# A change to a kernel

A Trainium2 kernel in raw Bass. Each change is traced through the code before it is run; then its result is given, and at the end why.

## The inputs

From the reference program:

~~~python
kernel_name = 'mk_xattn_ffn_d1_seqx_r4_6cc75c'
~~~

The reference program's inputs, by name, type and shape:

~~~text
x: float32 [4, 512, 512]
ctx_2048: float32 [4, 1601, 512]
L0_xattn_q_w: float32 [512, 512]
L0_xattn_q_b: float32 [512]
L0_xattn_k_w: float32 [512, 512]
L0_xattn_k_b: float32 [512]
L0_xattn_v_w: float32 [512, 512]
L0_xattn_v_b: float32 [512]
L0_xattn_k_img_w: float32 [512, 512]
L0_xattn_k_img_b: float32 [512]
L0_xattn_v_img_w: float32 [512, 512]
L0_xattn_v_img_b: float32 [512]
L0_xattn_o_w: float32 [512, 512]
L0_xattn_o_b: float32 [512]
L0_xattn_norm_q_w: float32 [512]
L0_xattn_norm_k_w: float32 [512]
L0_xattn_norm_k_img_w: float32 [512]
L0_ffn_router_w: float32 [32, 512]
L0_ffn_e_bias: float32 [32]
L0_ffn_W_gate: float32 [32, 512, 256]
L0_ffn_W_up: float32 [32, 512, 256]
L0_ffn_W_down: float32 [32, 256, 512]
L0_ffn_shared_gate: float32 [512, 512]
L0_ffn_shared_up: float32 [512, 512]
L0_ffn_shared_down: float32 [512, 512]
~~~

## The kernel

This version passes the check below. Parts that the changes do not touch are left out, as marked.

~~~python
from contextlib import ExitStack
import numpy as np
import concourse.bass as bass
from concourse import mybir
ALU = mybir.AluOpType
ACT = mybir.ActivationFunctionType
F32 = mybir.dt.float32
F16 = mybir.dt.float16
U32 = mybir.dt.uint32
P = 128
BASE = 16512
B, L, D = 4, 512, 512
T = B * L
NC = D // P
HEADS, HD = 16, 32
NG = HEADS // 4
# ... lines 17 to 22 left out
QT = L // P
# ... lines 24 to 42 left out
E, TOPK, CAP, I = 32, 4, 80, 256
GRP, TOPG = 8, 3
NT = T // P
I2 = 512
NI = I2 // P
TROW = D + E
DUMMY = P
# ... lines 50 to 54 left out
SG, SU, SD = range(3)
# ... lines 56 to 73 left out
        self.ident = at("ident", 202 * KB_, [P, P], F16)
# ... lines 75 to 84 left out
        self.swt = [self.sg, self.su, self.sd]
# ... lines 86 to 88 left out
        self.x1s = [at(f"x1s{i}", o * KB_, [P, 4, D], F32) for i, o in enumerate((74, 82, 90, 100))]
        self.hs = at("hs", 182 * KB_, [P, 2, NI, D], F16)
# ... lines 91 to 105 left out
        self.before = at("before", 73 * KB_ + 512, [P, P], F16)
# ... lines 107 to 124 left out
def attention_program(nc, m, d, x1_dram, x2_dram, table, out):
    with ExitStack() as ctx:
        def event(name):
            return ctx.enter_context(nc.semaphore(name))
        wts, keys, vals, quer, attn, nums, work = (
            m.wts, m.keys, m.vals, m.quer, m.attn, m.nums, m.work)
        sel, mxrow, vec, raw, hl0, rcp, ident = (
# ... lines 132 to 134 left out
        swt, sstage, x2t = m.swt, m.sstage, m.x2t
        ps = ctx.enter_context(nc.psum_tensor("ps", [P, 8, 512], F32))
# ... lines 137 to 146 left out
        xs = [halves(11), halves(19)]
# ... lines 148 to 165 left out
        st6, mv, rs, rs2 = small[:, 6:12], small[:, 12:14], small[:, 14:15], small[:, 15:16]
# ... lines 167 to 173 left out
        NUM, DEN, TURN, XTURN = 6, 7, 4, 5
# ... lines 175 to 199 left out
        n_norm, n_hi, n_lo, n_turn, n_out = (event("n_norm"), event("n_hi"), event("n_lo"), event("n_turn"),
                                             event("n_out"))
        s_tab, s_x2 = [event("s_tab0"), event("s_tab1")], [event("s_x20"), event("s_x21")]
# ... lines 203 to 208 left out
        def upto(eng, sem, n):
            if n > 0:
                eng.wait_ge(sem, n)
# ... lines 212 to 234 left out
        def _(sp):
# ... lines 236 to 241 left out
            def load_x(bb, b):
                sp.dma_start(xraw, d["x"][b * L:(b + 1) * L, :].rearrange("(j p) n -> p j n", p=P)).then_inc(s_x, 16)
# ... lines 244 to 248 left out
            def residual(q, b, j):
                if j >= 2:
                    sp.wait_ge(n_norm, xn(q, j - 2))
                upto(sp, s_st[j % 2], 16 * ((q * QT + j) // 2))
                sp.dma_start(xres[j % 2], d["x"][b * L + j * P:b * L + (j + 1) * P, :]).then_inc(s_xres[j % 2], 16)
            def store(q, b, j):
                sp.wait_ge(o_out, xn(q, j))
                sp.dma_start(x1_dram[b * L + j * P:b * L + (j + 1) * P, :], xres[j % 2]).then_inc(s_st[j % 2], 16)
            def store_norm(q, b, j):
                sp.wait_ge(n_norm, xn(q, j))
                sp.dma_start(table[b * L + j * P:b * L + (j + 1) * P, 0:D], xn2[j % 2]).then_inc(s_tab[j % 2], 16)
            def store_turned(q, b, j):
                sp.wait_ge(n_out, xn(q, j))
                sp.dma_start(x2_dram[b * L + j * P:b * L + (j + 1) * P, :], x2st[j % 2]).then_inc(s_x2[j % 2], 16)
            def load_turned(b):
                sp.dma_start(x2t[b][:, :, :, :, :].rearrange("p j a c k -> p j (a c k)"),
                             x2_dram[b * L:(b + 1) * L, :].rearrange("(j p) n -> p j n", p=P)).then_inc(s_xt, 16)
            def one_pass(p):
# ... lines 267 to 278 left out
                for bb, b in passes(p):
# ... lines 280 to 283 left out
                    for i in range(SLOTS):
# ... lines 285 to 296 left out
                        if bb == 0 and i == 6:
                            sp.wait_ge(s_z0, 2)
                            zero = mxrow[:, :, :].rearrange("p g q -> p (g q)").bitcast(F32)
                            sp.dma_start(table[T:T + DUMMY, :], zero[:, 0:TROW]).then_inc(s_zero, 16)
# ... lines 301 to 324 left out
                for j in range(2):
                    for sem in (s_st, s_tab, s_x2):
# ... lines 327 to 338 left out
        def _(pool):
            pool.memset(ident[:, :], 0.0).then_inc(s_i0, 1)
# ... lines 341 to 346 left out
            def key_scale(bb, i):
                pool.wait_ge(k_sq, slot(bb, i))
                pool.tensor_scalar(rtmp, ssq[i % 2], 1.0 / D, 1e-6, ALU.mult, ALU.add).then_inc(k_var, 1)
# ... lines 350 to 352 left out
            def x_scale(bb, j):
                pool.wait_ge(x_mv, xn(bb, j))
                pool.tensor_scalar(rs2, mv[:, 1:2], 1.0, 1e-5, ALU.mult, ALU.add).then_inc(x_var, 1)
                pool.wait_ge(x_var, xn(bb, j))
                pool.tensor_tensor(rs, rs2, mhalf, ALU.pow).then_inc(x_rs, 1)
            def out_scale(q, j):
                pool.wait_ge(n_mv, xn(q, j))
                pool.tensor_scalar(rs2n, mvn[j % 2][:, 1:2], 1.0, 1e-5, ALU.mult, ALU.add).then_inc(n_var, 1)
# ... lines 361 to 384 left out
        def _(act):
# ... lines 386 to 388 left out
            def ctx_high(bb, k):
                act.wait_ge(s_raw[k % 2], 16 * loads(bb, k))
                upto(act, v_mm, kvn(bb, k) - 3 if k >= 3 else 0)
                act.copy(hl[k % 3][:, 0, :], raw[:, k % 2, :]).then_inc(c_hi, 1)
# ... lines 393 to 399 left out
            def key_high(bb, i):
                act.wait_ge(k_norm, slot(bb, i))
                upto(act, k_turn, slot(bb, i) - 2 if i >= 2 else 0)
                act.copy(stack[i % 2][:, 0, :], kraw[i % 2]).then_inc(k_hi, 1)
# ... lines 404 to 407 left out
            def x_high(bb, j):
                act.wait_ge(x_norm, xn(bb, j))
                upto(act, x_turn, xn(bb, j) - 2 if j >= 2 else 0)
                act.copy(xs[j % 2][:, 0, :], xnorm).then_inc(x_hi, 1)
            def x_store(bb, j):
                act.wait_ge(x_turn, xn(bb, j))
                act.copy(xt[:, j, :], xturned).then_inc(x_out, 1)
            def out_high(q, g):
                act.wait_ge(a_at, gn(q, g))
                act.copy(attn[:, g, 0, :], nums[:, g, 0, :]).then_inc(a_hi, 1)
            def norm_high(q, j):
                act.wait_ge(n_norm, xn(q, j))
                upto(act, n_turn, xn(q, j) - 2)
                act.copy(xs2[j % 2][:, 0, :], xn2[j % 2]).then_inc(n_hi, 1)
            def norm_store(q, j):
                act.wait_ge(n_turn, xn(q, j))
                upto(act, s_x2[j % 2], 16 * ((q * QT + j) // 2))
                act.copy(x2st[j % 2], ps[:, 7 - j % 2, :].bitcast(F16)).then_inc(n_out, 1)
# ... lines 426 to 460 left out
            def exponentials(bb, b):
                if b > 0:
                    for j in range(2):
                        for sem in (s_st, s_tab, s_x2):
# ... lines 465 to 497 left out
        def _(dve):
            def weight_low(p, w):
                dve.wait_ge(w_hi, 6 * p + W_ORDER.index(w) + 1)
                dve.scalar_tensor_tensor(wts[:, w, 1, :], wstage[w], WS, wts[:, w, 0, :], ALU.mult,
                                         ALU.subtract).then_inc(w_lo, 1)
            def ctx_low(bb, k):
                dve.wait_ge(c_hi, kvn(bb, k))
                dve.tensor_tensor(hl[k % 3][:, 1, :], raw[:, k % 2, :], hl[k % 3][:, 0, :],
                                  ALU.subtract).then_inc(c_lo, 1)
# ... lines 507 to 534 left out
            def key_low(bb, i):
                dve.wait_ge(k_hi, slot(bb, i))
                dve.tensor_tensor(stack[i % 2][:, 1, :], kraw[i % 2], stack[i % 2][:, 0, :],
                                  ALU.subtract).then_inc(k_lo, 1)
# ... lines 539 to 547 left out
            def x_stats(bb, j):
# ... lines 549 to 552 left out
                dve.bn_aggr(mv, st6).then_inc(x_mv, 1)
            def x_normed(bb, j):
                dve.wait_ge(x_rs, xn(bb, j))
                dve.tensor_scalar(xnorm, xraw[:, j, :], mv[:, 0:1], rs, ALU.subtract, ALU.mult).then_inc(x_norm, 1)
            def x_low(bb, j):
                dve.wait_ge(x_hi, xn(bb, j))
                dve.tensor_tensor(xs[j % 2][:, 1, :], xnorm, xs[j % 2][:, 0, :], ALU.subtract).then_inc(x_lo, 1)
            def weigh(q, g):
                dve.wait_ge(a_sel, gn(q, g))
                dve.tensor_tensor(nums[:, g, 1, :], nums[:, g, 1, :], ps[:, NUM, :], ALU.mult).then_inc(a_mi, 1)
                dve.tensor_tensor(nums[:, g, 0, :], nums[:, g, 0, :], ps[:, DEN, :], ALU.mult).then_inc(a_mt, 1)
# ... lines 564 to 567 left out
            def out_low(q, g):
                dve.wait_ge(a_hi, gn(q, g))
                dve.tensor_tensor(attn[:, g, 1, :], nums[:, g, 0, :], attn[:, g, 0, :], ALU.subtract).then_inc(a_lo, 1)
# ... lines 571 to 580 left out
            def out_norm(q, j):
                dve.wait_ge(n_rs, xn(q, j))
                upto(dve, s_tab[j % 2], 16 * ((q * QT + j) // 2))
                dve.tensor_scalar(xn2[j % 2], xres[j % 2], mvn[j % 2][:, 0:1], rsn[j % 2], ALU.subtract,
                                  ALU.mult).then_inc(n_norm, 1)
            def norm_low(q, j):
                dve.wait_ge(n_hi, xn(q, j))
                dve.tensor_tensor(xs2[j % 2][:, 1, :], xn2[j % 2], xs2[j % 2][:, 0, :], ALU.subtract).then_inc(n_lo, 1)
            def ffn_weight(p, i):
                dve.wait_ge(s_fw[i], 16 * (p + 1))
                dve.tensor_scalar(swt[i][:, 0, :], sstage[i][:, :], WS, None, ALU.mult).then_inc(f_whi, 1)
                dve.wait_ge(f_whi, 3 * p + i + 1)
                dve.scalar_tensor_tensor(swt[i][:, 1, :], sstage[i][:, :], WS, swt[i][:, 0, :], ALU.mult,
                                         ALU.subtract).then_inc(f_wlo, 1)
# ... lines 595 to 683 left out
            def maxima(bb):
# ... lines 685 to 698 left out
                for g in range(NG):
                    dve.tensor_scalar(mh[:, g, :, :, 0:2], mx[:, g, :, :, :].rearrange("p h t s -> p t h s"),
                                      -1.0 / SHIFT, None, ALU.mult).then_inc(m_neg, 1)
                dve.wait_ge(m_turn, bb - B + 1)
                dve.tensor_copy(mxrow[:, :, :].rearrange("p g q -> p (g q)"),
                                ps[:, 0:2, :].rearrange("p a n -> p (a n)").bitcast(F16)).then_inc(m_row, 1)
# ... lines 705 to 731 left out
            dve.tensor_scalar(chk[:, 1, :], chk[:, 1, :], 1.0 / SAFE, ODD, ALU.is_lt, ALU.mult).then_inc(f_chk, 1)
# ... lines 733 to 742 left out
        def _(pe):
            PARTS = ((0, 0), (0, 1), (1, 0))
            def product(out, lhs, w, cols=slice(0, P)):
                steps = [(c, a, z) for c in range(NC) for a, z in PARTS]
                for k, (c, a, z) in enumerate(steps):
                    mm = pe.matmul(out, lhs(a, c)[:, cols], wts[:, w, z, c * D:(c + 1) * D],
                                   start=(k == 0), stop=(k == len(steps) - 1))
                return mm
            def mixed(bank, lhs, wt, wi):
                steps = [(c, a, z) for c in range(NC) for a, z in PARTS]
                for k, (c, a, z) in enumerate(steps):
                    for lo, hi, w in ((0, SPLIT, wt), (SPLIT, P, wi)):
                        mm = pe.matmul(ps[lo:hi, bank, :], lhs(a, c)[:, lo:hi], wts[:, w, z, c * D:(c + 1) * D],
# ... lines 756 to 759 left out
            def key(bb, i):
# ... lines 761 to 767 left out
                if i in Q_AT:
# ... lines 769 to 772 left out
                    product(ps[:, bank, :], lambda a, c: xt[:, j, a * D + c * P:a * D + (c + 1) * P], WQ).then_inc(k_mm, 1)
# ... lines 774 to 780 left out
                else:
                    product(ps[:, bank, :], ctx_lhs(k), WK if k > 2 else WKI).then_inc(k_mm, 1)
            def value(bb, k):
# ... lines 784 to 790 left out
                else:
                    if bb % B == 0 and k == 0:
                        pe.wait_ge(w_lo, 6 * (bb // B) + 2)
                    product(ps[:, bank, :], ctx_lhs(k), WV if k > 2 else WVI).then_inc(v_mm, 1)
# ... lines 795 to 802 left out
            def turn_x(bb, j):
# ... lines 804 to 806 left out
                for a in range(2):
                    for c in range(NC):
                        tr = pe.transpose(xturned[:, (a * NC + c) * P:(a * NC + c + 1) * P],
                                          xs[j % 2][:, a, c * P:(c + 1) * P], ident[:, :])
                tr.then_inc(x_turn, 1)
            def spread(bb, q, g):
# ... lines 813 to 817 left out
                for t, bank in ((1, NUM), (0, DEN)):
                    mm = pe.matmul(ps[:, bank, :], sel[:, g, t, :], rcp[:, :], start=True, stop=True)
                mm.then_inc(a_sel, 1)
            def output(q, j):
# ... lines 822 to 829 left out
                if j == 3:
                    pe.wait_ge(n_out, xn(q, 0))
                product(ps[:, 6 + j % 2, :], lambda a, c: attn[:, c, a, j * P:(j + 1) * P], WO).then_inc(o_mm, 1)
            def turn_out(q, j):
                pe.wait_ge(n_lo, xn(q, j))
                if j < 3:
                    pe.wait_ge(o_out, xn(q, j + 1))
                else:
                    pe.wait_ge(n_out, xn(q, 1))
                bank = ps[:, 7 - j % 2, :].bitcast(F16)
                for a in range(2):
                    for c in range(NC):
                        tr = pe.transpose(bank[:, (a * NC + c) * P:(a * NC + c + 1) * P],
                                          xs2[j % 2][:, a, c * P:(c + 1) * P], ident[:, :])
                tr.then_inc(n_turn, 1)
# ... lines 845 to 864 left out
            def score_maxima(bb):
# ... lines 866 to 869 left out
                if bb % B > 0:
                    pe.wait_ge(o_out, xn(out_batch(bb - 1), QT - 1))
                    pe.wait_ge(n_out, xn(out_batch(bb - 1), QT - 1))
                for g in range(NG):
                    for h in range(4):
                        for t in range(QT):
                            k = (g * 4 + h) * QT + t
                            bank = 4 * (k % 2)
                            upto(pe, m_max, n0 + k - 1 if k >= 2 else 0)
                            for c, (a, z) in enumerate(((0, 512), (512, 1024), (1024, TXT), (TXT, TXT + IMG))):
                                for e, (ka, qa) in enumerate(PARTS):
                                    mm = pe.matmul(ps[:, bank + c, 0:z - a],
                                                   quer[h * HD:(h + 1) * HD, g, qa, t * P:(t + 1) * P],
                                                   keys[h * HD:(h + 1) * HD, g, ka, a:z], start=(e == 0), stop=(e == 2))
                            mm.then_inc(m_sc, 1)
                pe.wait_ge(m_neg, (bb - B + 1) * (1 + NG))
                row = ps[:, 0:2, :].rearrange("p a n -> p (a n)").bitcast(F16)
                for g in range(NG):
                    for t in range(QT):
                        at = (g * QT + t) * P
                        tr = pe.transpose(row[:, at:at + P], mh[:, g, t, :, :].rearrange("p h r -> p (h r)"), ident[:, :])
                tr.then_inc(m_turn, 1)
                pe.wait_ge(m_row, bb - B + 1)
            def attention(bb, b, p):
                def scores(s):
# ... lines 895 to 904 left out
                    terms = [(keys[:, g, ka, t * P:(t + 1) * P], quer[:, g, qa, :]) for ka, qa in PARTS]
                    if p == 1:
                        terms.append((mark[:, 0 if n > 2 else 2 if n == 2 else 1, :], mxrow[:, g, :]))
                    for e, (k, q) in enumerate(terms):
                        for h in range(4):
                            pair = (2 * s + h // 2) % 3
                            mm = pe.matmul(ps[:, 2 * pair + h % 2, :], k[h * HD:(h + 1) * HD, :],
                                           q[h * HD:(h + 1) * HD, :], start=(e == 0), stop=(e == len(terms) - 1))
                    mm.then_inc(a_sc, 1)
                def numerator(s, a, z, first, last):
                    g, n = s // KT, s % KT
                    for h in range(4):
                        mm = pe.matmul(ps[h * HD:(h + 1) * HD, NUM, :],
                                       vals[a:z, ORDER[n], g * P + h * HD:g * P + (h + 1) * HD],
                                       prob[a:z, s % PROBS, h, :], start=first, stop=last)
                    return mm
                def denominator(g, kind, src, rows, a=0, z=L, first=False, last=False):
                    for h in range(4):
                        mm = pe.matmul(ps[h * HD:(h + 1) * HD, DEN, a:z], ones[0:rows, kind, g, :],
                                       src[0:rows, h, a:z], start=first, stop=last)
                    return mm
                def weighted(s):
                    g, n = s // KT, s % KT
                    pe.wait_ge(a_exp, unit(bb, 2 * s + 1))
                    if n == 0:
                        if g == 0:
                            if b > 0:
                                pe.wait_ge(o_out, xn(out_batch(bb - 1), QT - 1))
                                pe.wait_ge(n_out, xn(out_batch(bb - 1), QT - 1))
# ... lines 934 to 947 left out
                    else:
                        numerator(s, 0, P, False, n == KT - 1).then_inc(a_av, 1)
                        if g > 0 and n in (6, 8):
                            if n == 6:
                                pe.wait_ge(a_sum, added(bb, g - 1, ADDS - 1))
                            at = 0 if n == 6 else L // 2
                            mm = denominator(g - 1, 0, sums[(g - 1) % 2], P, at, at + L // 2)
                            if n == 8:
                                mm.then_inc(a_den, 1)
# ... lines 957 to 1001 left out
def ffn_program(nc, m, d, x1_dram, x2_dram, table, out):
    with ExitStack() as ctx:
        def event(name):
            return ctx.enter_context(nc.semaphore("f_" + name))
        wts, vec, nums, attn, sel, rcp, ident, small = m.wts, m.vec, m.nums, m.attn, m.sel, m.rcp, m.ident, m.small
        swt, x2t, x1s, hs, oneh, ioS, rt, gt = m.swt, m.x2t, m.x1s, m.hs, m.oneh, m.ioS, m.rt, m.gt
        ex, rc, m16, c16, pv16, rwt, rraw, gidx, top8 = (
            m.ex, m.rc, m.m16, m.c16, m.pv16, m.rwt, m.rraw, m.gidx, m.top8)
        identf, before, ones16, io32, ebias, ia, ib, idx = (
            m.identf, m.before, m.ones16, m.io32, m.ebias, m.ia, m.ib, m.idx)
# ... lines 1012 to 1014 left out
        ps = ctx.enter_context(nc.psum_tensor("f_ps", [P, 8, 512], F32))
        mhalf, vbias = small[:, 16:17], small[:, 20:24]
# ... lines 1017 to 1029 stand in the diff
        s_sc = event("s_sc")
        s_const, s_i0 = event("s_const"), event("s_i0")
        r_lo = event("r_lo")
        t_sel, t_mt, t_at, t_hi, t_lo = (event(n) for n in ("t_sel", "t_mt", "t_at", "t_hi", "t_lo"))
        t_bias, t_mm, t_out = event("t_bias"), event("t_mm"), event("t_out")
        n_mv, n_var, n_rs = event("n_mv"), event("n_var"), event("n_rs")
        n_norm, n_hi, n_lo, n_turn, n_out = (event(n) for n in ("n_norm", "n_hi", "n_lo", "n_turn", "n_out"))
# ... lines 1037 to 1040 left out
        f_gu, f_e, f_t, f_h, f_hi, f_lo = (event(n) for n in ("f_gu", "f_e", "f_t", "f_h", "f_hi", "f_lo"))
        f_dn, f_ac = event("f_dn"), event("f_ac")
# ... lines 1043 to 1045 left out
        def upto(eng, sem, n):
            if n > 0:
                eng.wait_ge(sem, n)
# ... lines 1049 to 1056 left out
        def _(sp):
            for e, ahead in ((m_xc, 1), (m_w, 1), (m_t, 1), (m_h, 2), (m_ht, 1), (m_hc, 1), (m_y, 2), (m_yf, 2)):
                sp.sem_inc(e, ahead)
            sp.dma_start(x1t[:, :, :], d["x"][(B - 1) * L:B * L, :].rearrange("(j p) n -> p j n", p=P)).then_inc(s_xr, 16)
            sp.dma_start(rraw[:, :], d["rw"]).then_inc(s_r, 16)
# ... lines 1062 to 1077 stand in the diff
                    sp.wait_ge(f_ac, j + 1)
                    sp.dma_start(out[j * P:(j + 1) * P, :], x1s[k][:, q, :]).then_inc(s_o, 16)
            results(0)
            sp.wait_ge(e_wv, 1)
            sp.dma_start(table[0:T, D:TROW].rearrange("(j p) n -> p j n", p=P), rt[5][:, :, :]).then_inc(s_wt, 16)
# ... lines 1083 to 1091 left out
            sp.wait_ge(s_o, 16 * NT)
            sp.wait_ge(s_sc, 16 * E)
        @block.gpsimd
        def _(pool):
# ... lines 1096 to 1108 left out
            for j in range(QT):
                pool.tensor_tensor(x1t[:, j, :], x1t[:, j, :], vec[:, OB, :], ALU.add).then_inc(t_bias, 1)
            for j in range(QT):
                pool.wait_ge(n_mv, j + 1)
                upto(pool, n_rs, j)
# ... lines 1114 to 1126 stand in the diff
                i = (n - 1) % RING
                pool.indirect_dma_start(out=xg[i][:, :], out_offset=None, in_=table[:, :],
                                        in_offset=bass.IndirectOffsetOnAxis(ap=idx[:, n - 1:n], axis=0)).then_inc(
# ... lines 1130 to 1136 left out
            pool.wait_ge(s_o, 16 * NT)
# ... lines 1138 to 1146 left out
        def _(act):
            def out_high(g):
                act.wait_ge(t_at, g + 1)
                act.copy(attn[:, g, 0, :], nums[:, g, 0, :]).then_inc(t_hi, 1)
            def gate_tanh(n):
                act.wait_ge(f_gu, n + 1)
                upto(act, f_t, n)
                act.activation(ex[:, :], ps[:, n % 2, :], ACT.Tanh, scale=0.5 / WS).then_inc(f_e, 1)
            def gate_high(n):
                act.wait_ge(f_h, n + 1)
                if n % NI == 0:
                    upto(act, f_dn, n)
# ... lines 1159 to 1166 stand in the diff
                         ps[:, TURN_BANK[j], :].bitcast(F16)).then_inc(n_out, 1)
            for g in range(NG):
                out_high(g)
# ... lines 1170 to 1176 left out
            norm_high(3)
            norm_store(2)
            norm_store(3)
# ... lines 1180 to 1186 stand in the diff
            for k in range(CAP * E // 512):
# ... lines 1188 to 1194 stand in the diff
                act.wait_ge(m_gu, n)
                act.wait_ge(m_t, n)
                act.activation(eg[:, :], ps[0:CAP, 7 if u % 2 == 0 else 0, 0:I], ACT.Tanh, scale=0.5).then_inc(m_e, 1)
# ... lines 1198 to 1210 left out
        def _(dve):
# ... lines 1212 to 1216 left out
            TT = dve.tensor_tensor
            def weigh(g):
# ... lines 1219 to 1221 left out
                TT(nums[:, g, 1, :], nums[:, g, 1, :], ps[:, image, :], ALU.mult).then_inc(link, 1)
                TT(nums[:, g, 0, :], nums[:, g, 0, :], ps[:, text, :], ALU.mult).then_inc(t_mt, 1)
# ... lines 1224 to 1227 left out
            def out_low(g):
                dve.wait_ge(t_hi, g + 1)
                TT(attn[:, g, 1, :], nums[:, g, 0, :], attn[:, g, 0, :], ALU.subtract).then_inc(t_lo, 1)
            def out_rows(j):
                dve.wait_ge(t_mm, j + 1)
                dve.wait_ge(t_bias, j + 1)
                dve.scalar_tensor_tensor(x1t[:, j, :], ps[:, OUT_BANK[j], :], 1.0 / WS, x1t[:, j, :], ALU.mult,
                                         ALU.add).then_inc(t_out, 1)
                dve.wait_ge(t_out, j + 1)
                chain(dve.bn_stats(st6, x1t[:, j, :]))
# ... lines 1238 to 1249 stand in the diff
                dve.scalar_tensor_tensor(rc[:, :], ex[:, :], 1.0, ps[:, n % 2, :], ALU.add, ALU.mult).then_inc(f_t, 1)
                dve.wait_ge(f_t, n + 1)
                dve.scalar_tensor_tensor(rc[:, :], rc[:, :], 0.5 / WS / WS, ps[:, 2 + n % 2, :], ALU.mult,
                                         ALU.mult).then_inc(f_h, 1)
            def gate_low(n):
# ... lines 1255 to 1261 stand in the diff
                    dve.scalar_tensor_tensor(xq, ps[:, 4 + q % 2, :], 1.0 / WS, xq, ALU.mult, ALU.add).then_inc(f_ac, 1)
            dve.memset(ia[:, :], 0.0).then_inc(s_const, 1)
            weigh(0)
# ... lines 1265 to 1270 left out
            chain(dve.tensor_scalar(rwt[:, 0, :], rraw[:, :], WS, None, ALU.mult))
            dve.scalar_tensor_tensor(rwt[:, 1, :], rraw[:, :], WS, rwt[:, 0, :], ALU.mult, ALU.subtract).then_inc(r_lo, 1)
# ... lines 1273 to 1276 left out
            gate(0)
            norm_low(0)
            gate_low(0)
# ... lines 1280 to 1294 left out
            chain(TT(sc[:, :, :], scores[:, :, :], ebias[:, :].unsqueeze(1).to_broadcast([P, NT, E]), ALU.add))
            q4 = sc[:, :, :].rearrange("p j (g k) -> p (j g) k", k=4)
            G = [fl(t) for t in gt]
            chain(TT(G[0], q4[:, :, 0], q4[:, :, 1], ALU.max))
            gate(1)
            chain(TT(G[1], q4[:, :, 0], q4[:, :, 1], ALU.min))
            gate_low(1)
            chain(TT(G[2], q4[:, :, 2], q4[:, :, 3], ALU.max))
            chain(TT(G[3], q4[:, :, 2], q4[:, :, 3], ALU.min))
            chain(TT(G[4], G[0], G[2], ALU.max))
            gate(2)
            chain(TT(G[5], G[0], G[2], ALU.min))
            gate_low(2)
            chain(TT(G[0], G[1], G[3], ALU.max))
            chain(TT(G[1], G[5], G[0], ALU.max))
            chain(TT(G[2], G[4], G[1], ALU.add))
            def top(values):
                for j in range(NT):
                    ins = dve.max(top8[:, j, :], values[:, j, :])
                chain(ins)
            def top_index(values):
                for j in range(NT):
                    ins = dve.max_index(gidx[:, j, :], top8[:, j, :], values[:, j, :])
                chain(ins)
            def is_rank(dst, r, iota, n):
                chain(TT(dst[:, :, :], gt[5][:, :, r:r + 1].to_broadcast([P, NT, n]),
                         iota[:, :].unsqueeze(1).to_broadcast([P, NT, n]), ALU.is_equal))
            gate(3)
            top(gt[2])
            gate_low(3)
            top_index(gt[2])
            chain(dve.tensor_copy(gt[5][:, :, :], gidx[:, :, :]))
            is_rank(gt[0], 0, io8, GRP)
            is_rank(gt[1], 1, io8, GRP)
# ... lines 1329 to 1361 stand in the diff
            chain(dve.tensor_scalar(wsum[:, :], wsum[:, :], 1e-20, None, ALU.add))
            chain(dve.reciprocal(wsum[:, :], wsum[:, :]))
# ... lines 1364 to 1369 stand in the diff
            chain(dve.tensor_scalar(fl(pv16), fl(masked), BIG, None, ALU.add))
            def one_hot(j):
                if j >= 2:
# ... lines 1373 to 1416 stand in the diff
                dve.tensor_copy(xgt[u % 2][:, :, :].rearrange("p c s -> p (c s)"), ps[:, 6, 0:NC * CAP]).then_inc(m_xc, 1)
                dve.wait_ge(s_g[u], count)
                if not isinstance(n, int) or n > RING:
                    dve.wait_ge(m_yf, n - RING + 2)
                dve.tensor_copy(wc[u][:, :], xg[u][:, bass.ds(n - 1 + D, 1)]).then_inc(m_w, 1)
            def hidden(n, u):
# ... lines 1423 to 1425 left out
                dve.scalar_tensor_tensor(hh[:, :], eg[:, :], 1.0, gu[:, 0:I], ALU.add, ALU.mult).then_inc(m_t, 1)
                dve.wait_ge(m_t, n + 1)
                dve.scalar_tensor_tensor(hh[:, :], hh[:, :], 0.5, gu[:, I:2 * I], ALU.mult, ALU.mult).then_inc(m_h, 1)
# ... lines 1429 to 1442 left out
        def _(pe):
            PARTS = ((0, 0), (0, 1), (1, 0))
            def product(out_, lhs, rhs, chunks):
                steps = [(c, a, z) for c in range(chunks) for a, z in PARTS]
                for k, (c, a, z) in enumerate(steps):
                    mm = pe.matmul(out_, lhs(a, c), rhs(z, c), start=(k == 0), stop=(k == len(steps) - 1))
                return mm
# ... lines 1450 to 1453 left out
            def output(j):
                if j == 0:
                    pe.wait_ge(t_lo, NG)
                if j == 3:
                    pe.wait_ge(t_out, 1)
                product(ps[:, OUT_BANK[j], :], lambda a, c: attn[:, c, a, j * P:(j + 1) * P],
                        lambda z, c: wts[:, WO, z, c * D:(c + 1) * D], NC).then_inc(t_mm, 1)
            def turn_out(j):
                pe.wait_ge(n_lo, j + 1)
                if j < 3:
                    pe.wait_ge(t_out, j + 2)
                else:
                    pe.wait_ge(n_out, 1)
                bank = ps[:, TURN_BANK[j], :].bitcast(F16)
# ... lines 1468 to 1474 stand in the diff
                    pe.wait_ge(n_out, j - LB + 1)
                return product(ps[:, ROUTER, j * E:(j + 1) * E], lambda a, c: x2t[j // QT][:, j % QT, a, c, :],
                               lambda z, c: rwt[:, z, c * E:(c + 1) * E], NC)
            def gate_up(n):
                bk, it = n // NI, n % NI
                upto(pe, f_h, n - 1)
                for w, bank in ((SG, n % 2), (SU, 2 + n % 2)):
# ... lines 1482 to 1496 stand in the diff
                for k in range(CAP * E // 512):
                    row, bank = slot_row(k)
                    mm = pe.matmul(ps[row:row + 1, bank, :], tok[:, j:j + 1], flat[:, k * 512:(k + 1) * 512],
                                   start=(j == 0), stop=(j == NT - 1))
                mm.then_inc(e_a2, 1)
# ... lines 1502 to 1504 left out
            gate_up(0)
# ... lines 1506 to 1513 left out
            pe.wait_ge(s_x2, 16)
            for j in range(2 * QT, 3 * QT):
                route(j)
            turn_out(2)
            turn_out(3)
# ... lines 1519 to 1558 stand in the diff
                for c in range(NC):
                    tr = pe.transpose(ps[:, 6, c * CAP:(c + 1) * CAP], xg[u][:, c * P:(c + 1) * P], identf[0:CAP, 0:CAP])
                tr.then_inc(m_xt, 1)
            def gate_up_rows(n, u, count):
# ... lines 1563 to 1565 left out
                for c in range(NC):
                    mm = pe.matmul(ps[0:CAP, 7 if u % 2 == 0 else 0, :], xgt[u % 2][:, c, :], wring[:, u, c * 512:(c + 1) * 512],
                                   start=(c == 0), stop=(c == NC - 1))
                mm.then_inc(m_gu, 1)
# ... lines 1570 to 1575 left out
            def down_rows(n, u):
                pe.wait_ge(m_hc, n + 1)
                pe.wait_ge(m_yf, n)
                for c in range(2):
# ... lines 1580 to 1586 stand in the diff
            gate_up_rows(1, 0, 16)
            def experts(o, last):
                for k in range(RING):
# ... lines 1590 to 1599 left out
def lay_ffn(inputs):
    f = {k[len("L0_ffn_"):]: np.asarray(v) for k, v in inputs.items() if k.startswith("L0_ffn_")}
    def chunks(w):
        k, n = w.shape
        return w.reshape(k // P, P, n).transpose(1, 0, 2).reshape(P, -1)
    w3 = np.stack([chunks(f["shared_gate"].T), chunks(f["shared_up"].T), chunks(f["shared_down"].T)])
    gu = np.concatenate([f["W_gate"], f["W_up"]], axis=2).reshape(E, NC, P, 2 * I).transpose(0, 2, 1, 3).reshape(E, P, -1)
    dn = f["W_down"].reshape(E, 2, P, D).transpose(0, 2, 1, 3).reshape(E, P, -1)
    return {"rw": chunks(f["router_w"].T), "ebias": f["e_bias"], "w3": w3, "wx": np.concatenate([gu, dn], axis=2)}
def build(nc, d, out):
    x1_dram = nc.dram_tensor("x1", (T, D), F32).ap()
    x2_dram = nc.dram_tensor("x2t_rows", (T, 2 * D), F16).ap()
    table = nc.dram_tensor("table", (T + DUMMY, TROW), F32).ap()
    m = Memory(nc)
    attention_program(nc, m, d, x1_dram, x2_dram, table, out)
    ffn_program(nc, m, d, x1_dram, x2_dram, table, out)
def kernel(**inputs):
# ... lines 1617 to 1626 left out
    return result[:T].reshape(B, L, D)
~~~

## The check

Each version is built for the chip and then run in the instruction-level simulator with its race detector on. The run must end, and the outputs must be finite and agree with the reference within bounds. A version can fail by a data race, a semaphore race, a deadlock, NaN or inf, wrong values, a read of memory that it has not written, or a refusal by the build. The simulator fills memory that was never written with NaN and refuses most reads of bytes that still belong to an earlier tile.

## Change 1, to the kernel above

~~~diff
--- before.py
+++ after.py
@@ -1017,13 +1017,13 @@
         st6, mv, var, rs = small[:, 25:31], [small[:, 32 + 2 * j:34 + 2 * j] for j in range(QT)], small[:, 44:45], \
             [small[:, 40 + j:41 + j] for j in range(QT)]
         spare = nums[:, :, :, :].rearrange("p g s q -> p (g s) q")
-        xn = [spare[:, j, :] for j in range(2)]
-        xs = [spare[:, 2 + j, :].bitcast(F16).rearrange("p (s n) -> p s n", s=2) for j in range(2)]
+        xn = [spare[:, j, :] for j in range(QT)]
+        xs = [spare[:, QT + j, :].bitcast(F16).rearrange("p (s n) -> p s n", s=2) for j in range(QT)]
         x1t = x1s[B - 1]
         LB = (B - 1) * QT
         s_r, s_xr = event("s_r"), event("s_xr")
         s_xl = event("s_xl")
-        s_x2, s_tab = event("s_x2"), [event("s_tab0"), event("s_tab1")]
+        s_x2, s_tab = event("s_x2"), event("s_tab")
         s_o, s_ia, s_wt = event("s_o"), event("s_ia"), event("s_wt")
         s_ring = [event(f"s_ring{i}") for i in range(RING)]
         s_g = [event(f"s_g{i}") for i in range(RING)]
@@ -1062,16 +1062,16 @@
             sp.dma_start(ebias[:, :], d["ebias"].partition_broadcast(P)).then_inc(s_r, 16)
             sp.dma_start(x2t[2][:, :, :, :, :].rearrange("p j a c k -> p j (a c k)"),
                          x2_dram[2 * L:3 * L, :].rearrange("(j p) n -> p j n", p=P)).then_inc(s_x2, 16)
-            for k in range(B - 1):
-                sp.dma_start(x1s[k][:, :, :], x1_dram[k * L:(k + 1) * L, :].rearrange("(j p) n -> p j n", p=P)).then_inc(
-                    s_xl, 16)
             for e in range(RING - 1):
                 sp.dma_start(wring[:, e, :], d["wx"][e]).then_inc(s_ring[e], 16)
             sp.wait_ge(t_sel, NG)
             sp.dma_start(wring[:, RING - 1, :], d["wx"][RING - 1]).then_inc(s_ring[RING - 1], 16)
             for j in range(QT):
                 sp.wait_ge(n_norm, j + 1)
-                sp.dma_start(table[(LB + j) * P:(LB + j + 1) * P, 0:D], xn[j % 2]).then_inc(s_tab[j % 2], 16)
+                sp.dma_start(table[(LB + j) * P:(LB + j + 1) * P, 0:D], xn[j]).then_inc(s_tab, 16)
+            for k in range(B - 1):
+                sp.dma_start(x1s[k][:, :, :], x1_dram[k * L:(k + 1) * L, :].rearrange("(j p) n -> p j n", p=P)).then_inc(
+                    s_xl, 16)
             def results(k):
                 for q in range(QT):
                     j = k * QT + q
@@ -1114,13 +1114,12 @@
                 pool.tensor_scalar(var, mv[j][:, 1:2], 1.0, 1e-5, ALU.mult, ALU.add).then_inc(n_var, 1)
                 pool.wait_ge(n_var, j + 1)
                 pool.tensor_tensor(rs[j], var, mhalf, ALU.pow).then_inc(n_rs, 1)
-            pool.wait_ge(t_lo, NG)
+            pool.wait_ge(n_turn, QT)
             pool.iota(ioS[:, :, :], [[1, CAP], [0, E]], base=0, channel_multiplier=0, allow_small_or_imprecise_dtypes=True).then_inc(c, 1)
             pool.iota(tok[:, :], [[P, NT]], base=-T, channel_multiplier=1, allow_small_or_imprecise_dtypes=True).then_inc(c, 1)
             pool.iota(sio[:, :], [[1, 1]], base=0, channel_multiplier=1, allow_small_or_imprecise_dtypes=True).then_inc(c, 1)
             pool.wait_ge(e_idx, 1)
-            for j in range(2):
-                pool.wait_ge(s_tab[j], 32)
+            pool.wait_ge(s_tab, 16 * QT)
             pool.wait_ge(s_wt, 16)
             pool.wait_ge(f_gu, 2 * NI)
             def gather(n):
@@ -1159,8 +1158,7 @@
                 act.copy(hs[:, 0, n % NI, :], rc[:, :]).then_inc(f_hi, 1)
             def norm_high(j):
                 act.wait_ge(n_norm, j + 1)
-                upto(act, n_turn, j - 1)
-                act.copy(xs[j % 2][:, 0, :], xn[j % 2]).then_inc(n_hi, 1)
+                act.copy(xs[j][:, 0, :], xn[j]).then_inc(n_hi, 1)
             def norm_store(j):
                 act.wait_ge(n_turn, j + 1)
                 act.copy(x2t[B - 1][:, j, :, :, :].rearrange("p a c k -> p (a c k)"),
@@ -1180,7 +1178,7 @@
             act.wait_ge(e_r, 1)
             act.activation(rt[0][:, :, :].rearrange("p j e -> p (j e)"), ps[:, ROUTER, :], ACT.Exp,
                            scale=-1.0 / WS).then_inc(e_ez, 1)
-            for n in range(1, 14):
+            for n in range(1, 15):
                 gate_tanh(n)
                 gate_high(n)
             act.wait_ge(e_a2, NT)
@@ -1188,7 +1186,7 @@
                 row, bank = slot_row(k)
                 cp = act.copy(arow_sb[:, k * 512:(k + 1) * 512], ps[row:row + 1, bank, :])
             cp.then_inc(e_ar, 1)
-            for n in range(14, 4 * NI):
+            for n in range(15, 4 * NI):
                 gate_tanh(n)
                 gate_high(n)
             def expert(n, u):
@@ -1238,12 +1236,10 @@
                 dve.bn_aggr(mv[j], st6).then_inc(n_mv, 1)
             def out_norm(j):
                 dve.wait_ge(n_rs, j + 1)
-                if j >= 2:
-                    dve.wait_ge(s_tab[j % 2], 16)
-                dve.tensor_scalar(xn[j % 2], x1t[:, j, :], mv[j][:, 0:1], rs[j], ALU.subtract, ALU.mult).then_inc(n_norm, 1)
+                dve.tensor_scalar(xn[j], x1t[:, j, :], mv[j][:, 0:1], rs[j], ALU.subtract, ALU.mult).then_inc(n_norm, 1)
             def norm_low(j):
                 dve.wait_ge(n_hi, j + 1)
-                TT(xs[j % 2][:, 1, :], xn[j % 2], xs[j % 2][:, 0, :], ALU.subtract).then_inc(n_lo, 1)
+                TT(xs[j][:, 1, :], xn[j], xs[j][:, 0, :], ALU.subtract).then_inc(n_lo, 1)
             def gate(n):
                 dve.wait_ge(f_e, n + 1)
                 upto(dve, f_lo, n)
@@ -1255,7 +1251,7 @@
                 dve.wait_ge(f_hi, n + 1)
                 TT(hs[:, 1, n % NI, :], rc[:, :], hs[:, 0, n % NI, :], ALU.subtract).then_inc(f_lo, 1)
             def residual(bk):
-                dve.wait_ge(s_xl, 16 * min(bk + 1, B - 1))
+                dve.wait_ge(s_xl, 16 * (B - 1))
                 for q in range(4):
                     dve.wait_ge(f_dn, bk * 4 + q + 1)
                     xq = x1s[bk][:, q, :]
@@ -1329,33 +1325,33 @@
             chain(TT(gt[0][:, :, :], gt[0][:, :, :], gt[1][:, :, :], ALU.add))
             is_rank(gt[1], 2, io8, GRP)
             chain(TT(gt[0][:, :, :], gt[0][:, :, :], gt[1][:, :, :], ALU.add))
+            gate(4)
             residual(0)
+            gate_low(4)
             chain(TT(masked[:, :, :].rearrange("p j (g k) -> p (j g) k", k=4), q4,
                      G[0].unsqueeze(2).to_broadcast([P, NT * GRP, 4]), ALU.mult))
             chain(dve.tensor_scalar(fl(masked), fl(masked), 0.0, None, ALU.add))
-            gate(4)
+            gate(5)
             top(masked)
-            gate_low(4)
+            gate_low(5)
             top_index(masked)
-            gate(5)
+            gate(6)
             chain(dve.tensor_copy(gt[5][:, :, :], gidx[:, :, :]))
             is_rank(mask, 0, io32, E)
-            gate_low(5)
+            gate_low(6)
             is_rank(tmp, 1, io32, E)
             chain(TT(mask[:, :, :], mask[:, :, :], tmp[:, :, :], ALU.add))
             is_rank(tmp, 2, io32, E)
-            gate(6)
+            gate(7)
             chain(TT(mask[:, :, :], mask[:, :, :], tmp[:, :, :], ALU.add))
             is_rank(tmp, 3, io32, E)
-            gate_low(6)
+            gate_low(7)
             chain(TT(mask[:, :, :], mask[:, :, :], tmp[:, :, :], ALU.add))
             chain(dve.tensor_copy(fl(m16), fl(mask)))
             for j in range(1, NT):
                 chain(TT(c16[:, j, :], c16[:, j - 1, :], m16[:, j - 1, :], ALU.add))
                 if j == 5:
-                    gate(7)
-                if j == 10:
-                    gate_low(7)
+                    gate(8)
             dve.sem_inc(e_m16, 1)
             chain(TT(fl(tmp), fl(scores), fl(mask), ALU.mult))
             chain(dve.tensor_reduce(wsum[:, :], tmp[:, :, :], mybir.AxisListType.X, ALU.add))
@@ -1364,6 +1360,7 @@
             chain(dve.scalar_tensor_tensor(wv[:, :, :], tmp[:, :, :], RSCALE, wsum[:, :].unsqueeze(2).to_broadcast([P, NT, E]),
                                            ALU.mult, ALU.mult))
             residual(1)
+            gate_low(8)
             dve.wait_ge(e_pos, 1)
             chain(dve.scalar_tensor_tensor(fl(tmp), ps[:, POSITION, :], float(CAP), fl(mask), ALU.is_lt, ALU.mult))
             chain(dve.scalar_tensor_tensor(fl(masked), ps[:, POSITION, :], -BIG, fl(tmp), ALU.add, ALU.mult))
@@ -1373,44 +1370,36 @@
                     dve.wait_ge(e_a2, j - 1)
                 TT(oneh[:, j % 2, :, :], ioS[:, :, :], pv16[:, j, :].unsqueeze(1).to_broadcast([P, CAP, E]),
                    ALU.is_equal).then_inc(e_oh, 1)
-            for j in range(2):
-                dve.wait_ge(s_tab[j], 32)
+            dve.wait_ge(s_tab, 16 * QT)
             one_hot(0)
             one_hot(1)
             chain(TT(fl(wv), fl(wv), fl(tmp), ALU.mult))
             dve.sem_inc(e_wv, 1)
-            gate(8)
-            gate_low(8)
-            for j in (2, 3, 4):
-                one_hot(j)
-            gate(9)
-            gate_low(9)
-            for j in (5, 6, 7):
-                one_hot(j)
-            gate(10)
-            gate_low(10)
-            for j in (8, 9, 10):
-                one_hot(j)
-            gate(11)
-            gate_low(11)
-            for j in (11, 12):
-                one_hot(j)
+            for n in range(9, 13):
+                gate(n)
+                if n < 12:
+                    gate_low(n)
+                one_hot(2 * (n - 8))
+                one_hot(2 * (n - 8) + 1)
             residual(2)
-            for j in (13, 14, 15):
-                one_hot(j)
-            gate(12)
             gate_low(12)
+            one_hot(10)
+            one_hot(11)
             gate(13)
             gate_low(13)
+            for j in (12, 13):
+                one_hot(j)
+            gate(14)
+            gate_low(14)
+            for j in (14, 15):
+                one_hot(j)
+            gate(15)
+            gate_low(15)
             dve.wait_ge(s_ia, 16)
             chain(dve.tensor_scalar(ib[:, :], ia[:, :], 0.0, None, ALU.is_equal))
             chain(dve.tensor_scalar(ib[:, :], ib[:, :], sio[0:CAP, 0:1], None, ALU.mult))
             chain(dve.scalar_tensor_tensor(ib[:, :], ia[:, :], float(T), ib[:, :], ALU.add, ALU.add))
             dve.tensor_copy(idx[:, :], ib[:, :]).then_inc(e_idx, 1)
-            gate(14)
-            gate_low(14)
-            gate(15)
-            gate_low(15)
             residual(3)
             def rows(n, u, count):
                 dve.wait_ge(m_xt, n)
@@ -1468,7 +1457,7 @@
                 for a in range(2):
                     for c in range(NC):
                         tr = pe.transpose(bank[:, (a * NC + c) * P:(a * NC + c + 1) * P],
-                                          xs[j % 2][:, a, c * P:(c + 1) * P], ident[:, :])
+                                          xs[j][:, a, c * P:(c + 1) * P], ident[:, :])
                 tr.then_inc(n_turn, 1)
             def route(j):
                 if j >= LB:
@@ -1482,15 +1471,27 @@
                     mm = product(ps[:, bank, :], lambda a, c: swt[w][:, a, c * D + it * P:c * D + (it + 1) * P],
                                  lambda z, c: x2t[bk][:, :, z, c, :], NC)
                 mm.then_inc(f_gu, 1)
-            def down(bk):
+            def down_part(bk, q, chunks):
+                for c in chunks:
+                    for a, z in PARTS:
+                        mm = pe.matmul(ps[:, 4 + q % 2, :], hs[:, a, c, q * P:(q + 1) * P],
+                                       swt[SD][:, z, c * D:(c + 1) * D], start=(c == 0 and (a, z) == PARTS[0]),
+                                       stop=(c == NI - 1 and (a, z) == PARTS[-1]))
+                return mm
+            def down_first(bk):
+                pe.wait_ge(f_lo, bk * NI + NI - 1)
+                if bk == 0:
+                    pe.wait_ge(n_out, QT)
+                for q in range(2):
+                    upto(pe, f_ac, bk * 4 + q - 1)
+                    down_part(bk, q, range(NI - 1))
                 pe.wait_ge(f_lo, bk * NI + NI)
-                for q in range(4):
-                    n = bk * 4 + q + 1
-                    upto(pe, f_ac, n - 2)
-                    if n <= 2:
-                        pe.wait_ge(n_out, QT)
-                    product(ps[:, 4 + q % 2, :], lambda a, c: hs[:, a, c, q * P:(q + 1) * P],
-                            lambda z, c: swt[SD][:, z, c * D:(c + 1) * D], NI).then_inc(f_dn, 1)
+                for q in range(2):
+                    down_part(bk, q, (NI - 1,)).then_inc(f_dn, 1)
+            def down_last(bk):
+                for q in range(2, 4):
+                    pe.wait_ge(f_ac, bk * 4 + q - 1)
+                    down_part(bk, q, range(NI)).then_inc(f_dn, 1)
             def slots_of(j):
                 pe.wait_ge(e_oh, j + 1)
                 flat = oneh[:, j % 2, :, :].rearrange("p s e -> p (s e)")
@@ -1519,40 +1520,39 @@
             for j in range(3 * QT, NT):
                 rt_last = route(j)
             rt_last.then_inc(e_r, 1)
-            for n in range(1, 4):
+            for n in range(1, 5):
                 gate_up(n)
-            down(0)
-            for n in range(4, 8):
+            down_first(0)
+            down_last(0)
+            for n in range(5, 9):
                 gate_up(n)
-            down(1)
+            down_first(1)
+            down_last(1)
             pe.wait_ge(s_const, N_CONST)
             pe.wait_ge(e_m16, 1)
             flat = lambda t: t[:, :, :].rearrange("p j e -> p (j e)")
             pe.wait_ge(e_ez, 1)
             pe.matmul(ps[:, POSITION, :], before[:, :], flat(m16), start=True, stop=False)
             pe.matmul(ps[:, POSITION, :], ones16[:, :], flat(c16), start=False, stop=True).then_inc(e_pos, 1)
-            gate_up(8)
-            slots_of(0)
-            slots_of(1)
-            gate_up(9)
-            for j in (2, 3, 4):
-                slots_of(j)
-            gate_up(10)
-            for j in (5, 6, 7):
-                slots_of(j)
-            gate_up(11)
-            for j in (8, 9, 10):
-                slots_of(j)
-            gate_up(12)
-            down(2)
-            for j in (11, 12):
-                slots_of(j)
+            for n in range(9, 13):
+                gate_up(n)
+                slots_of(2 * (n - 9))
+                slots_of(2 * (n - 9) + 1)
+            down_first(2)
+            slots_of(8)
+            slots_of(9)
+            down_last(2)
+            slots_of(10)
+            slots_of(11)
             gate_up(13)
-            for j in (13, 14, 15):
-                slots_of(j)
+            slots_of(12)
+            slots_of(13)
             gate_up(14)
+            slots_of(14)
+            slots_of(15)
             gate_up(15)
-            down(3)
+            down_first(3)
+            down_last(3)
             def turn_rows(n, u, count):
                 pe.wait_ge(s_g[u], count)
                 pe.wait_ge(m_xc, n)
@@ -1580,7 +1580,6 @@
                     mm = pe.matmul(ps[0:CAP, 2 + u % 2, :], ht[u % 2][:, c, :], wring[:, u, 2048 + c * D:2048 + (c + 1) * D],
                                    start=(c == 0), stop=(c == 1))
                 mm.then_inc(m_y, 1)
-            pe.wait_ge(f_ac, NT)
             pe.wait_ge(e_ar, 1)
             turn_rows(1, 0, 16)
             turn_rows(2, 1, 16)
~~~

### Trace

1. Hunks in order.
   - `xn`, `xs` go from two slots to four; `xs` moves to `nums` rows 4 to 7. `s_tab` becomes one semaphore.
   - SP: the `x1s` loads (`s_xl`) move behind the table stores.
   - Pool: the iota wait goes from `t_lo` to `n_turn, QT`, and the gather waits `s_tab` 64.
   - ACT: `norm_high` loses its `n_turn` wait; the `e_ar` copy moves from after gate 13 to after gate 14.
   - DVE: `out_norm` loses its `s_tab` wait; `residual` waits 48; gates, one_hots and residuals are reordered; `e_idx` follows gate 15.
   - PE: `turn_out` reads `xs[j]`; `down` splits into `down_first`/`down_last`; slots are regrouped; `pe.wait_ge(f_ac, NT)` is removed.

2. Shapes. `spare` is `nums` as "p (g s) q", which gives 8 rows for g=4, s=2. The rows are indexed `j` 0..3 and `QT + j` 4..7, all in range. An fp32 row of 512 bitcast to F16 has 1024 elements, split as (2, 512), as before.

3. Are `nums` rows 4 to 7 still live when `xs` is written? `out_high` and `out_low` read `nums[:, g, 0, :]`. `output(0)` has `pe.wait_ge(t_lo, NG)`, then `t_mm`, `n_mv`, `n_rs`, `n_norm` follow, and `norm_high` waits `n_norm`. So every old read precedes the first `xn` or `xs` write.

4. Removed waits on `xn`/`xs`. The `n_turn` wait in `norm_high` and the `s_tab` wait in `out_norm` guarded slot reuse at j>=2. With four slots nothing is reused among j=0..3, so both hazards are gone.

5. What is overlaid on those rows later? Addresses of `ioS` and `oneh` are not printed. The old pool wrote `ioS` after `t_lo`, with no wait for the last transposes, so `ioS` could not safely lie in rows 0 to 3, which held live `xn`/`xs`. It may lie in rows 4 to 7. The new wait `n_turn, QT` comes after the last transpose that reads any `xs`, and behind it n_lo and n_hi cover the writers. `oneh` is written after `dve.wait_ge(s_tab, 16 * QT)`, hence after all four stores have read `xn`; transposes are ordered by `e_pos`, a later PE instruction.

6. `s_tab` counting: four DMAs of 16 make 64, and both waiters ask for 64. The total is met only when all have landed, so no partial-count ambiguity arises. `s_xl` likewise: three loads make 48, and `residual` waits for 48, which also removes dependence on the order in which the loads finish.

7. Can the moved `x1s` loads stall? SP needs `t_sel` NG and `n_norm` 1..4. DVE gives `n_norm` in `out_norm`; `residual(0)` is much later. `results(0)` comes after the loads on SP. No cycle. The x1s bytes were loaded even earlier before, so the later load opens no new overlap with their previous owners.

8. First trip of the gates. PE does `gate_up(1..4)`: n=4 needs `f_h` 3, from `gate(2)`. `down_first(0)` waits `f_lo` 3 and `n_out` 4, opens banks 4 and 5 with chunks 0..2, waits `f_lo` 4, and closes both with `f_dn` 1, 2. The groups sit in different banks, so neither start clears the other's bits. ACT runs `gate_tanh(4)` on `f_gu` 5, then `gate_high(4)` blocks on `f_dn` 4. DVE runs `gate(4)` on `f_e` 5 and `f_lo` 4, then `residual(0)`. It gives `f_ac` 1, 2, which `down_last(0)` wants for q=2 and q=3; `f_dn` 3, 4 follow, ACT goes on, and `gate_low(4)` ends. The early `gate(4)` is what a reader would suspect of deadlock; nothing it needs lies behind `f_dn`.

9. Is `hs` overwritten early? `gate_high(4)` waits `f_dn` 4, when all four q have read every chunk. While chunks 0..2 are read, only chunk 3 is being written. This closes.

10. Middle trip. `gate(8)` sits at j=5: `f_gu` 9 comes from `gate_up(8)`, before `down_first(1)`. `e_m16` rises before `residual(1)`. `down_first(1)` waits `f_lo` 7, 8 and `f_ac` 3, 4, all done. `residual(1)` and `down_last(1)` exchange `f_ac` 5, 6 for `f_dn` 7, 8. `gate_high(8)` gets `f_dn` 8, then `gate_low(8)` runs. `rc` stays live between `gate(8)` and `gate_low(8)`; the printed instructions between write `tmp`, `wsum`, `wv`, `c16` and `x1s`, not `rc` by name. Addresses are left out.

11. One-hots. `one_hot(j)` waits `e_a2 >= j-1`, that is `slots_of(j-2)`. For n=9, one_hot(2), (3) need slots 0, 1, which PE issues after `gate_up(9)`. For n=12, one_hot(8), (9) need slots 6, 7, issued after `gate_up(12)`; `gate(12)` needs `f_e` 13, which follows `gate_up(12)`, and `f_lo` 12 from `gate_low(11)`. PE then runs `down_first(2)` with `f_lo` 11, 12 and `f_ac` 7, 8, giving `f_dn` 9, 10; slots 8, 9 have `e_oh` 10 already. `down_last(2)` needs `f_ac` 9, 10 from `residual(2)`, which needs `f_dn` 9, 10. After `f_dn` 12, `gate_low(12)` finishes and one_hot(10), (11) find `e_a2` 9, 10.

12. Last trip. `gate_up(13)`, slots 12, 13, `gate_up(14)`, slots 14, 15 and `gate_up(15)` match the DVE order. ACT does gate 14, waits `e_a2` 16, copies, then gate 15. DVE issues one_hot(15) before `gate(15)`, so ACT is released. `s_ia` follows `e_ar`; `residual(3)` still comes after that wait, and its SP neighbours are left out. `down_first(3)` needs `f_lo` 16, given by `gate_low(15)`.

13. The removed `f_ac, NT` on PE. `turn_rows(1)` writes bank 6 after `e_ar`, while `residual(3)` may still read banks 4 and 5: distinct banks. `turn_rows(2)` waits `m_xc` 2 (one ahead at start), so it needs the DVE copy of `rows(1)`, which is queued after `residual(3)`. VectorE's queue is strict FIFO in the Trainium skill's PSUM page, so that copy follows the bank reads. `gate_up_rows` reads `xgt`; its waits are left out, but the PE order puts it behind that same `turn_rows(2)` in the printed calls. Banks 0 to 3 were last read by `gate(15)`, earlier on DVE. `xg` is still guarded by `s_g`.

14. Split accumulation: start at c=0 with the first pair and stop at c=3 with the last, once per bank; 9 plus 3 products equal the old 12. Intervening slot matmuls fall between closed groups.

15. Every count closes on printed lines. The riskiest access is the pool's iota over possible `xs` rows, closed by `pool.wait_ge(n_turn, QT)`; next is `turn_rows(1)` without `f_ac`, closed by bank 6 and `m_xc`. What remains is an unseen address overlap of rows 4 to 7 with an early tile. The forecast is a pass.

Verdict before the run: it passes the check (chance of passing: 83 in 100).

### Result

The version passed the check. It also gave the right result on a Trainium2 chip.

## Why change 1 passed

A near version failed with a semaphore race:

~~~text
SemaphoreRace: DVE (I-28448) waits for semaphore $193 f_s_xl >= 16, which can be met by SP (I-27604) (incremented it to 16) and also by SP (I-27606) (incremented it to 48): on hardware the wait may pass after either.
~~~

From that version to this one:

~~~diff
--- before.py
+++ after.py
@@ -1252,5 +1252,5 @@
                 TT(hs[:, 1, n % NI, :], rc[:, :], hs[:, 0, n % NI, :], ALU.subtract).then_inc(f_lo, 1)
             def residual(bk):
-                dve.wait_ge(s_xl, 16 * min(bk + 1, B - 1))
+                dve.wait_ge(s_xl, 16 * (B - 1))
                 for q in range(4):
                     dve.wait_ge(f_dn, bk * 4 + q + 1)
~~~

The near version broke at `s_xl`. One semaphore counts three DMAs that this change issues behind the table stores. `residual` now has `dve.wait_ge(s_xl, 16 * (B - 1))`, and 48 is reached only when all three loads have landed.

The near version differs only in that line. It kept `16 * min(bk + 1, B - 1)`, and its message names that wait: `f_s_xl >= 16`, which SP I-27604 (to 16) or I-27606 (to 48) can meet.

The rule comes from the message and the Trainium skill's DMA page: when DMAs in flight share a semaphore, a later one's early engine increments can fill the count before the first has landed.

The kernel before the change had the same low wait and passed. Likely what protected it: the loads were issued before the stores, and `out_norm` waited `s_tab[j % 2]` for 16 before any `residual`. By the DMA page a semaphore increment lands only after every earlier write of that SDMA engine, and a 128-partition transfer uses all 16 engines, so that wait covered the loads. This change moves the loads behind the stores and deletes that wait. No message states this protection; restoring either one alone is not run.

The trace in hindsight. Step 6 decided it: "`residual` waits for 48, which also removes dependence on the order in which the loads finish". It does not say why the lower wait had been safe before the move. Step 13 is wrong in a detail: `gate(15)` reads banks 1 and 3 only, and the gates' last reads of banks 0 and 2 are in `gate(14)`, which is also earlier on DVE, so its conclusion stands. Step 15's "Every count closes on printed lines" is too strong, because the line that raises `s_ia` is left out. Steps 5 and 10 rest on addresses that are left out, and step 12's "`s_ia` follows `e_ar`" on SP lines that are left out. Step 15 ranks the `iota` over possible `xs` rows as riskiest, while the near run shows the `s_xl` count was an exposed place. The pass settles, for the simulator and for the chip run reported, the doubt about rows 4 to 7 and the removed `f_ac` wait.

To carry over. When DMAs that share one semaphore are moved later, or a wait on a DMA issued behind them is deleted, check each wait below their full total: use the total, or find what still orders all the increments before it, or what orders each increment that it does not count after the wait or after the increments that it counts.
